# A change to a kernel

A Trainium2 kernel in Tile for eight cores. Each change is traced through the code before it is run; then its result is given, and at the end why.

## The reference

~~~python
import numpy as np
import jax
import jax.numpy as jnp
def _softmax(x, axis=-1):
    return jax.nn.softmax(x, axis=axis)
def _gelu(x):
    return jax.nn.gelu(x, approximate=True)
def _silu(x):
    return jax.nn.silu(x)
def _sigmoid(x):
    return jax.nn.sigmoid(x)
def _layernorm(x, axis=-1, eps=1e-05):
    m = jnp.mean(x, axis=axis, keepdims=True)
    v = jnp.var(x, axis=axis, keepdims=True)
    return (x - m) / jnp.sqrt(v + eps)
def _scatter_add(tgt, idx, src, axis=0):
    return tgt.at[idx].add(src)
def _segment_sum(src, seg, n):
    return jax.ops.segment_sum(src, seg, n)
kernel_name = 'mk_adaln_ffn_d1_seqx_r8_a5725b'
def setup_float32(seed: int=0):
    np.random.seed(seed)
    _w = jnp.asarray
    def _rec_inputs():
        import jax
        import jax.numpy as jnp
        _rk = jax.random.key(0)
        x = -0.000125 + 0.9999 * jax.random.normal(jax.random.fold_in(_rk, 1), (32, 128, 128), jnp.float32)
        _lenS = 128 - jax.random.randint(jax.random.fold_in(_rk, 7), (32,), 0, max(1, 128 // 4) + 1, jnp.int32)
        _lenS2 = 128 - jax.random.randint(jax.random.fold_in(_rk, 8), (32,), 0, max(1, 128 // 4) + 1, jnp.int32)
        cond_1024 = -0.00493535 + 1.00056 * jax.random.normal(jax.random.fold_in(_rk, 11), (32, 128), jnp.float32)
        return (x, cond_1024)
    x, cond_1024 = _rec_inputs()
    def _L0_cond_setup():
        import jax, jax.numpy as jnp
        import numpy as np
        import math
        N, T, D, H = (64, 64, 128, 128)
        key = jax.random.key(0)
        k1, k2, k3, k4 = jax.random.split(key, 4)
        x = jax.random.normal(k1, (N, T, D), dtype=jnp.float32)
        h0 = jax.random.normal(k2, (N, H), dtype=jnp.float32)
        Wx = jax.random.normal(k3, (D, 4 * H), dtype=jnp.float32) / math.sqrt(D)
        Wh = jax.random.normal(k4, (H, 4 * H), dtype=jnp.float32) / math.sqrt(H)
        b = jnp.zeros((4 * H,), dtype=jnp.float32)
        return {'x': x, 'h0': h0, 'Wx': Wx, 'Wh': Wh, 'b': b}
    _L0_cond_all = _L0_cond_setup()
    _L0_cond_in = {k: v for k, v in _L0_cond_all.items() if k in ('Wx', 'Wh', 'b')}
    del _L0_cond_all
    def _L0_ffn_setup():
        import jax, jax.numpy as jnp
        import numpy as np
        D, H, O, E, TOPK = (128, 512, 128, 8, 2)
        B, S = (4, 128)
        key = jax.random.key(0)
        ks = jax.random.split(key, 12)
        std = 0.02
        return {'hidden_states': jax.random.normal(ks[0], (B, S, D), dtype=jnp.float32), 'norm_weight': jnp.ones((D,), dtype=jnp.float32), 'router_w': jax.random.normal(ks[1], (E, D), dtype=jnp.float32) * std, 'sw1': jax.random.normal(ks[2], (D, H), dtype=jnp.float32) * (1.0 / np.sqrt(D)), 'sb1': jnp.zeros((H,), dtype=jnp.float32), 'sw2': jax.random.normal(ks[3], (H, O), dtype=jnp.float32) * (1.0 / np.sqrt(H)), 'sb2': jnp.zeros((O,), dtype=jnp.float32), 'ew1': jax.random.normal(ks[4], (E, D, H), dtype=jnp.float32) * (1.0 / np.sqrt(D)), 'eb1': jnp.zeros((E, H), dtype=jnp.float32), 'ew2': jax.random.normal(ks[5], (E, H, O), dtype=jnp.float32) * (1.0 / np.sqrt(H)), 'eb2': jnp.zeros((E, O), dtype=jnp.float32)}
    _L0_ffn_all = _L0_ffn_setup()
    _L0_ffn_in = {k: v for k, v in _L0_ffn_all.items() if k in ('norm_weight', 'router_w', 'sw1', 'sb1', 'sw2', 'sb2', 'ew1', 'eb1', 'ew2', 'eb2')}
    del _L0_ffn_all
    return {'x': x, 'cond_1024': cond_1024, 'L0_cond_Wx': _L0_cond_in['Wx'], 'L0_cond_Wh': _L0_cond_in['Wh'], 'L0_cond_b': _L0_cond_in['b'], 'L0_ffn_norm_weight': _L0_ffn_in['norm_weight'], 'L0_ffn_router_w': _L0_ffn_in['router_w'], 'L0_ffn_sw1': _L0_ffn_in['sw1'], 'L0_ffn_sb1': _L0_ffn_in['sb1'], 'L0_ffn_sw2': _L0_ffn_in['sw2'], 'L0_ffn_sb2': _L0_ffn_in['sb2'], 'L0_ffn_ew1': _L0_ffn_in['ew1'], 'L0_ffn_eb1': _L0_ffn_in['eb1'], 'L0_ffn_ew2': _L0_ffn_in['ew2'], 'L0_ffn_eb2': _L0_ffn_in['eb2']}
def reference_float32(x, cond_1024, L0_cond_Wx, L0_cond_Wh, L0_cond_b, L0_ffn_norm_weight, L0_ffn_router_w, L0_ffn_sw1, L0_ffn_sb1, L0_ffn_sw2, L0_ffn_sb2, L0_ffn_ew1, L0_ffn_eb1, L0_ffn_ew2, L0_ffn_eb2):
    import jax
    import jax.numpy as jnp
    def _L0_cond_ref(x, h0, Wx, Wh, b):
        import jax, jax.numpy as jnp
        import numpy as np
        import math
        N, T, D, H = (64, 64, 128, 128)
        Hdim = h0.shape[1]
        c0 = jnp.zeros_like(h0)
        xW = jnp.einsum('ntd,dk->tnk', x, Wx) + b
        def step(carry, xw_t):
            prev_h, prev_c = carry
            a = xw_t + prev_h @ Wh
            i = jax.nn.sigmoid(a[:, :Hdim])
            f = jax.nn.sigmoid(a[:, Hdim:2 * Hdim])
            o = jax.nn.sigmoid(a[:, 2 * Hdim:3 * Hdim])
            g = jnp.tanh(a[:, 3 * Hdim:])
            next_c = f * prev_c + i * g
            next_h = o * jnp.tanh(next_c)
            return ((next_h, next_c), next_h)
        _, hs = jax.lax.scan(step, (h0, c0), xW)
        return jnp.transpose(hs, (1, 0, 2))
    def _L0_ffn_ref(hidden_states, norm_weight, router_w, sw1, sb1, sw2, sb2, ew1, eb1, ew2, eb2):
        import jax, jax.numpy as jnp
        import numpy as np
        D, H, O, E, TOPK = (128, 512, 128, 8, 2)
        B, S = (4, 128)
        b, s, d = hidden_states.shape
        var = jnp.mean(jnp.square(hidden_states), axis=-1, keepdims=True)
        normed = hidden_states * jax.lax.rsqrt(var + 1e-08) * norm_weight
        shared = jnp.maximum(normed @ sw1 + sb1, 0.0) @ sw2 + sb2
        flat = normed.reshape(-1, d)
        T = flat.shape[0]
        probs = jax.nn.sigmoid(flat @ router_w.T)
        scores, idx = jax.lax.top_k(probs, TOPK)
        w = scores / (jnp.sum(scores, axis=-1, keepdims=True) + 1e-06)
        comb = jnp.zeros((T, E), dtype=flat.dtype)
        comb = comb.at[jnp.arange(T)[:, None], idx].add(w)
        h = jnp.maximum(jnp.einsum('td,edh->teh', flat, ew1) + eb1[None, :, :], 0.0)
        eo = jnp.einsum('teh,eho->teo', h, ew2) + eb2[None, :, :]
        routed = jnp.einsum('teo,te->to', eo, comb)
        return shared + routed.reshape(b, s, -1)
    x = x + _L0_ffn_ref(_L0_cond_ref(x, cond_1024, L0_cond_Wx, L0_cond_Wh, L0_cond_b), L0_ffn_norm_weight, L0_ffn_router_w, L0_ffn_sw1, L0_ffn_sb1, L0_ffn_sw2, L0_ffn_sb2, L0_ffn_ew1, L0_ffn_eb1, L0_ffn_ew2, L0_ffn_eb2)
    return x
_drawn_inputs = setup_float32
def setup_float32(seed=0):
    import zlib
    import numpy as np
    out = dict(_drawn_inputs(seed))
    spreads = {'L0_cond_b': (0.0, 0.1),
     'L0_ffn_norm_weight': (1.0, 0.2),
     'L0_ffn_sb1': (0.0, 0.1),
     'L0_ffn_sb2': (0.0, 0.1),
     'L0_ffn_eb1': (0.0, 0.1),
     'L0_ffn_eb2': (0.0, 0.1)}
    factors = {}
    for name, (base, spread) in spreads.items():
        noise = np.random.default_rng([zlib.crc32(name.encode()), seed]).standard_normal(out[name].shape)
        drawn = base * np.exp(spread * noise) if base else spread * noise
        out[name] = jnp.asarray(drawn.astype(out[name].dtype))
    for name, factor in factors.items():
        out[name] = (out[name] * factor).astype(out[name].dtype)
    return out
def setup_inputs():
    return {k: jnp.asarray(v).astype(jnp.bfloat16) for k, v in setup_float32(0).items()}
def reference(**inputs):
    out = reference_float32(**{k: v.astype(jnp.float32) for k, v in inputs.items()})
    return jax.tree.map(lambda v: v.astype(jnp.bfloat16), out)
~~~

## The kernel

This version passes the check below. Lines that stand in the diff are not repeated here, as marked.

~~~python
import numpy as np
import ml_dtypes
import concourse.bass as bass
from concourse import mybir
from concourse.kernels.custom_comms.mesh import tile_mesh_allgather_device
ACT = mybir.ActivationFunctionType
# ... lines 7 to 18 stand in the diff
def kernel(tc, ins, outs):
    nc = tc.nc
    x, out = ins["x"], outs[0]
# ... lines 22 to 54 stand in the diff
        w2 = cp.tile([128, E + 1, C, D], BF16, name="w2")
        sp.dma_start(out=w2[:, 0:E], in_=ins["L0_ffn_ew2"][:, :, :].rearrange("e (p c) o -> p e c o", c=C))
        sp.dma_start(out=w2[:, E], in_=ins["L0_ffn_sw2"][:, :].rearrange("(p c) o -> p c o", c=C))
        b1b = cp.tile([128, E + 1, C], BF16, name="b1b")
        sp.dma_start(out=b1b[:, 0:E], in_=ins["L0_ffn_eb1"][:, :].rearrange("e (p c) -> p e c", c=C))
        sp.dma_start(out=b1b[:, E], in_=ins["L0_ffn_sb1"][:].rearrange("(p c) -> p c", c=C))
        b2 = cp.tile([E + 1, D], BF16, name="b2")
        sp.dma_start(out=b2[0:E, :], in_=ins["L0_ffn_eb2"][:, :])
        sp.dma_start(out=b2[E:E + 1, :], in_=ins["L0_ffn_sb2"][:].rearrange("(a o) -> a o", a=1))
        rw = cp.tile([E, D], BF16, name="rw")
# ... lines 65 to 112 stand in the diff
                if i >= len(blocks):
                    return []
                s0, n = GROUPS[g]
                R = n * B
                k0, m = blocks[i]
                bank = pg.tile([128, 4, KB, R], F32, name=f"bank{g}")
                banks[g, i] = bank
# ... lines 120 to 140 stand in the diff
            for i, (k0, m) in enumerate(blocks):
                todo = [xpart(g, i + 1) for g in range(len(GROUPS))]
# ... lines 143 to 251 stand in the diff
                lo = W - 1 + L
                hf = hnat[g][:, :, lo:lo + L * (n - 1) + 1:L]
                nxt = [(s0, n - 1, hsave[g][:, :, 1:n], csave[g][:, :, 1:n], 0)]
                if g + 1 < len(GROUPS):
                    nxt.append((s0 + n - 1, 1, hsave[g + 1][:, :, 0:1], csave[g + 1][:, :, 0:1], n - 1))
                for d0, m, hs, cs, o0 in nxt:
                    pool.tensor_tensor(diff[:, 0, :, d0:d0 + m], hf[:, :, o0:o0 + m], hs, ALU.subtract)
                    pool.tensor_tensor(diff[:, 1, :, d0:d0 + m], cfin[g][:, :, o0:o0 + m], cs, ALU.subtract)
            dfl = diff[:].rearrange("p a b s -> p (a b s)")
            good = cp.tile([128, 2 * B * NB], BF16, name="good")
            pool.tensor_tensor(dfl, dfl, dfl, ALU.mult)
            pool.tensor_scalar(good[:], dfl, TOL * TOL, None, ALU.is_le)
            cnt = pm.tile([1, 2 * B * NB], F32, name="cnt", tag="m")
            pe.matmul(cnt[:], ones[:, 0:1], good[:], start=True, stop=True)
            tot = cp.tile([1, 1], F32, name="tot")
# ... lines 267 to 296 stand in the diff
~~~

## The check

Each version is built for the chip and then run in the instruction-level simulator with its race detector on. The run must end, and the outputs must be finite and agree with the reference within bounds. A version can fail by a data race, a semaphore race, a deadlock, NaN or inf, wrong values, a read of memory that it has not written, or a refusal by the build. The simulator fills memory that was never written with NaN and refuses most reads of bytes that still belong to an earlier tile. Tile gives a tile its slot at its first write; tiles of one tag take their slots in the order in which the code first writes them, while other ready work may be reordered; a deadlock over slots is found when the kernel is built. The race detector takes semaphore waits and drains, with what follows from them, as order. Queue order serves between TensorE's matmuls and transposes, except in the row-tile case below; on another engine it does not order a compute instruction's write after an earlier compute instruction's read, whatever the distance. It also counts as data races, when nothing orders them, two engines on one PSUM bank and 32-partition quadrant, reads included; two matmuls from different row tiles of one tiling mode into one bank and quadrant; and two Pool instructions in which different Q7 cores both read or both write the same 16 partitions, the cores being counted from each operand's start partition. A wait on an engine's compute instruction covers its earlier compute instructions. Most reads of SBUF or PSUM bytes last written under another tensor's name are refused, padding included.

## Change 1, to the kernel above

~~~diff
--- before.py
+++ after.py
@@ -7,12 +7,13 @@
 ALU = mybir.AluOpType
 F32, BF16, F16, I32 = mybir.dt.float32, mybir.dt.bfloat16, mybir.dt.float16, mybir.dt.int32
 B, T = 4, 128
-W, L, S = 24, 4, 26
-GROUPS = [(0, 9), (9, 9), (18, 8)]
+W, L, S = 24, 8, 13
+GROUPS = [(0, 5), (5, 4), (9, 4)]
 N = W + L
 TP = W + L * S
-TOL = 2.0 ** -8
+TOL = 2.0 ** -9
 E, H, D, C = 8, 512, 128, 4
+J = 4
 def input_shard_spec():
     cores = ("core_a", "core_b", "hbm")
     return {"x": (cores, None, None), "cond_1024": (cores, None)}
@@ -22,33 +23,33 @@
     pe, act, dve, pool, sp = nc.tensor, nc.scalar, nc.vector, nc.gpsimd, nc.sync
     with tc.sbuf_pool(name="const", bufs=1) as cp, \
             tc.sbuf_pool(name="work", bufs=3) as wp, \
-            tc.sbuf_pool(name="h1p", bufs=3) as hp:
+            tc.sbuf_pool(name="h1p", bufs=3) as hp, \
+            tc.psum_pool(name="pm", bufs=2) as pm:
         act.preload_act_table_set("sigmoid_and_others")
-        xN = cp.tile([128, B, D], BF16, name="xN")
-        sp.dma_start(out=xN[:], in_=x[:, :, :].rearrange("b t d -> t b d"))
+        xr = cp.tile([128, J, D], BF16, name="xr")
+        sp.dma_start(out=xr[:].rearrange("p j d -> p (j d)"),
+                     in_=x[:, :, :].flatten().rearrange("(p f) -> p f", p=128))
+        wx = cp.tile([128, 512], BF16, name="wx")
+        act.dma_start(out=wx[:], in_=ins["L0_cond_Wx"][:, :])
         ident_d = nc.inline_tensor(np.eye(128, dtype=ml_dtypes.bfloat16), name="ident")
         ident = cp.tile([128, 128], BF16, name="identity")
         sp.dma_start(out=ident[:], in_=ident_d[:, :])
-        wx = cp.tile([128, 512], BF16, name="wx")
-        act.dma_start(out=wx[:], in_=ins["L0_cond_Wx"][:, :])
         wh = cp.tile([128, 512], BF16, name="wh")
         act.dma_start(out=wh[:], in_=ins["L0_cond_Wh"][:, :])
         RM = max(n for _, n in GROUPS) * B
         KB = 512 // (4 * RM)
         selv = np.zeros((4, 4, KB * RM), np.float32)
-        selv[0, 0] = 0.5
-        selv[1, 1] = 0.5
-        selv[2, 3] = 0.5
-        selv[3, 2] = 1.0
+        for row, slot in enumerate((0, 1, 3, 2)):
+            selv[row, slot] = 1.0
         sel_d = nc.inline_tensor(selv.reshape(4, -1).astype(ml_dtypes.bfloat16), name="sel")
         sel = cp.tile([128, 4, KB, RM], BF16, name="sel_t")
         brow = cp.tile([128, 128], BF16, name="brow")
         pool.memset(sel[:], 0.0)
         pool.memset(brow[:], 0.0)
         sp.dma_start(out=sel[0:4].rearrange("p g k r -> p (g k r)"), in_=sel_d[:, :])
-        sp.dma_start(out=brow[0:4, :], in_=ins["L0_cond_b"][:].rearrange("(g d) -> g d", g=4))
+        act.dma_start(out=brow[0:4, :], in_=ins["L0_cond_b"][:].rearrange("(g d) -> g d", g=4))
         cond = cp.tile([B, D], BF16, name="cond")
-        act.dma_start(out=cond[:], in_=ins["cond_1024"][:, :])
+        sp.dma_start(out=cond[:], in_=ins["cond_1024"][:, :])
         w1 = cp.tile([128, E + 1, H], BF16, name="w1")
         sp.dma_start(out=w1[:, 0:E, :], in_=ins["L0_ffn_ew1"][:, :, :].rearrange("e d h -> d e h"))
         sp.dma_start(out=w1[:, E, :], in_=ins["L0_ffn_sw1"][:, :])
@@ -65,48 +66,19 @@
         sp.dma_start(out=rw[:], in_=ins["L0_ffn_router_w"][:, :])
         nwb = cp.tile([128, 1], BF16, name="nwb")
         sp.dma_start(out=nwb[:], in_=ins["L0_ffn_norm_weight"][:].rearrange("(p a) -> p a", a=1))
-        wxs = cp.tile([128, 512], BF16, name="wxs")
-        dve.tensor_scalar(wxs[:, 0:384], wx[:, 0:384], 0.5, None, ALU.mult)
-        dve.tensor_copy(wxs[:, 384:512], wx[:, 384:512])
-        whs = cp.tile([128, 512], BF16, name="whs")
-        dve.tensor_scalar(whs[:, 0:384], wh[:, 0:384], 0.25, None, ALU.mult)
-        dve.tensor_scalar(whs[:, 384:512], wh[:, 384:512], 0.5, None, ALU.mult)
         gcol = [slice(0, 128), slice(128, 256), slice(384, 512), slice(256, 384)]
         xT = cp.tile([128, B, TP], BF16, name="xT")
         if TP > T:
             pool.memset(xT[:, :, T:TP], 0.0)
+        hq = cp.tile([128, J, B, T // J], F16, name="hq")
         hnat, hsave, csave, cfin = [], [], [], []
-        for g, (s0, n) in enumerate(GROUPS):
-            hnat.append(cp.tile([128, B, L * (n - 1) + N], F16, name=f"hnat{g}"))
-            hsave.append(cp.tile([128, B, n], F16, name=f"hsave{g}"))
-            csave.append(cp.tile([128, B, n], F32, name=f"csave{g}"))
-        def cell(bank4, hrhs, c_in, out_h, tag, R, shape):
-            for g in range(4):
-                pe.matmul(bank4(g, g + 1), whs[:, gcol[g]], hrhs, start=False, stop=True, skip_group_check=True)
-            nst = wp.tile([128, 4, R], F32, name=f"st{tag}")
-            act.activation(c_in[:, 0:3, :], bank4(0, 3), ACT.Tanh)
-            og = wp.tile([128, R], F32, name=f"og{tag}")
-            act.activation(og[:], bank4(3, 4), ACT.Tanh)
-            pr = wp.tile([128, 2, R], F32, name=f"pr{tag}")
-            dve.scalar_tensor_tensor(pr[:], c_in[:, 0:2, :], 1.0, c_in[:, 2:4, :], ALU.add, ALU.mult)
-            dve.scalar_tensor_tensor(nst[:, 3, :], pr[:, 1, :], 0.5, pr[:, 0, :], ALU.mult, ALU.add)
-            tcell = wp.tile([128, R], F32, name=f"tc{tag}")
-            act.activation(tcell[:], nst[:, 3, :], ACT.Tanh, scale=0.5)
-            dve.scalar_tensor_tensor(out_h, shape(og[:]), 1.0, shape(tcell[:]), ALU.add, ALU.mult)
-            return nst
-        with tc.psum_pool(name="px", bufs=1) as px, tc.psum_pool(name="pg", bufs=2) as pg:
-            xps = px.tile([128, B, T], BF16, name="xps", tag="m")
-            for b in range(B):
-                pe.transpose(xps[:, b, :], xN[:, b, :], ident[:])
-            dve.tensor_copy(xT[:, :, 0:T], xps[:])
-            cps = px.tile([128, B], BF16, name="cps", tag="m")
+        with tc.psum_pool(name="pg", bufs=2) as pg:
+            for j in range(J):
+                xps = pm.tile([128, 128], BF16, name="xps", tag="m")
+                pe.transpose(xps[:], xr[:, j, :], ident[:])
+                dve.tensor_copy(xT[:, :, j:T:J], xps[:].rearrange("d (b q) -> d b q", b=B))
+            cps = pm.tile([128, B], BF16, name="cps", tag="m")
             pe.transpose(cps[:], cond[:], ident[0:B, 0:B])
-            h0 = cp.tile([128, B], F16, name="h0")
-            dve.tensor_scalar(h0[:], cps[:], 2.0, None, ALU.mult)
-            rps = px.tile([128, E], BF16, name="rps", tag="m")
-            pe.transpose(rps[:], rw[:], ident[0:E, 0:E])
-            rT = cp.tile([128, E], BF16, name="rT")
-            dve.tensor_copy(rT[:], rps[:])
             banks = {}
             blocks = [(k0, min(KB, N - k0)) for k0 in range(0, N, KB)]
             def xpart(g, i):
@@ -120,21 +92,33 @@
                 base = xT[:, 0:B, L * s0 + k0:L * s0 + k0 + m]
                 rhs = bass.AP(base.tensor, base.offset, [base.ap[0], [1, m], [TP, B], [L, n]])
                 def xm(q):
-                    pe.matmul(bank[:, q, 0:m, :], wxs[:, gcol[q]], rhs, start=(q == 0), stop=False,
+                    pe.matmul(bank[:, q, 0:m, :], wx[:, gcol[q]], rhs, start=(q == 0), stop=False,
                               skip_group_check=True)
                 def bm(q):
                     pe.matmul(bank[:, q, 0:m, :], brow[:], sel[:, q, 0:m, 0:R], start=False, stop=False,
                               skip_group_check=True)
                 return [(f, q) for q in range(4) for f in (xm, bm)]
-            sts, hprev = [], []
+            def bs(a):
+                return a.rearrange("p (b s) -> p b s", b=B)
+            gates, cells, hprev, cprev = [], [], [], []
             for g, (s0, n) in enumerate(GROUPS):
-                st = wp.tile([128, 4, n * B], F32, name=f"st{g}")
-                dve.memset(st[:, 3, :], 0.0)
-                sts.append(st)
+                R = n * B
+                hnat.append(cp.tile([128, B, L * (n - 1) + N], F16, name=f"hnat{g}"))
+                hsave.append(cp.tile([128, B, n], F16, name=f"hsave{g}"))
+                csave.append(cp.tile([128, B, n], F32, name=f"csave{g}"))
+                gates.append([cp.tile([128, 2, R, 2], F32, name=f"gate{g}_{u}") for u in range(2)])
+                cells.append([cp.tile([128, R, 2], F32, name=f"cell{g}_{u}") for u in range(2)])
+                for u in range(2):
+                    dve.memset(gates[g][u][:], 0.0)
+                c0 = wp.tile([128, R, 2], F32, name=f"c{g}")
+                dve.memset(c0[:], 0.0)
+                cprev.append(c0)
                 hz = cp.tile([128, B, n], F16, name=f"hz{g}")
                 pool.memset(hz[:], 0.0)
                 if g == 0:
-                    dve.tensor_copy(hz[:, :, 0], h0[:])
+                    dve.tensor_copy(hz[:, :, 0], cps[:])
+                    hz0 = cp.tile([128, B], F16, name="hz0")
+                    dve.tensor_copy(hz0[:], cps[:])
                 hprev.append(hz[:])
                 for f, q in xpart(g, 0):
                     f(q)
@@ -143,109 +127,135 @@
                 for kk in range(m):
                     k = k0 + kk
                     for g, (s0, n) in enumerate(GROUPS):
+                        R = n * B
                         bank = banks[g, i]
                         hv = hnat[g][:, :, k:k + L * (n - 1) + 1:L]
+                        gt, cl = gates[g][k % 2], cells[g][k % 2]
                         with tc.high_priority(offset=300):
-                            sts[g] = cell(lambda a, z: (bank[:, a, kk, :] if z == a + 1 else bank[:, a:z, kk, :]),
-                                          hprev[g], sts[g], hv, g, n * B,
-                                          lambda a: a.rearrange("p (b s) -> p b s", b=B))
-                        hprev[g] = hv
+                            for q in range(4):
+                                pe.matmul(bank[:, q, kk, :], wh[:, gcol[q]], hprev[g], start=False, stop=True,
+                                          skip_group_check=True)
+                            act.activation(gt[:, :, :, 1], bank[:, 0:2, kk, :], ACT.Sigmoid)
+                            act.activation(cl[:, :, 0], bank[:, 2, kk, :], ACT.Tanh)
+                            og = wp.tile([128, R], F32, name=f"og{g}")
+                            act.activation(og[:], bank[:, 3, kk, :], ACT.Sigmoid)
+                            dve.tensor_tensor(cl[:, :, 1], gt[:, 1, :, 1], cprev[g][:, :, 1], ALU.mult)
+                            cn = wp.tile([128, R, 2], F32, name=f"c{g}")
+                            dve.tensor_tensor_scan(cn[:].rearrange("p r u -> p (r u)"),
+                                                   gt[:, 0].rearrange("p r u -> p (r u)"),
+                                                   cl[:].rearrange("p r u -> p (r u)"), 0.0, ALU.mult, ALU.add)
+                            tcell = wp.tile([128, R], F32, name=f"tc{g}")
+                            act.activation(tcell[:], cn[:, :, 1], ACT.Tanh)
+                            dve.tensor_tensor(hv, bs(og[:]), bs(tcell[:]), ALU.mult)
+                        hprev[g], cprev[g] = hv, cn
                         td = todo[g]
                         for f, q in td[len(td) * kk // m:len(td) * (kk + 1) // m]:
                             f(q)
                         if k == W - 1:
                             pool.tensor_copy(hsave[g][:], hv)
-                            pool.tensor_copy(csave[g][:], sts[g][:, 3, :].rearrange("p (b s) -> p b s", b=B))
+                            pool.tensor_copy(csave[g][:], bs(cn[:, :, 1]))
+                        if k == W - 1 and g == 0:
+                            for j in range(J):
+                                pool.tensor_copy(hq[:, j, :, 0:W // J], hnat[0][:, :, j:W:J])
+                        if k >= W:
+                            q0 = (L * s0 + k) // J
+                            pool.tensor_copy(hq[:, k % J, :, q0:q0 + L // J * (n - 1) + 1:L // J], hv)
             for g, (s0, n) in enumerate(GROUPS):
-                cfin.append(sts[g][:, 3, :].rearrange("p (b s) -> p b s", b=B))
-        b1 = cp.tile([128, E + 1, C], F32, name="b1")
-        pool.tensor_copy(b1[:], b1b[:])
-        nws = cp.tile([128, 1], F32, name="nws")
-        pool.tensor_scalar(nws[:], nwb[:], float(np.sqrt(128.0)), None, ALU.mult)
-        ones = cp.tile([128, 128], BF16, name="ones")
-        pool.memset(ones[:], 1.0)
-        mhalf = cp.tile([128, 4], F32, name="mhalf")
-        pool.memset(mhalf[:], -0.5)
-        res = cp.tile([128, B, D], BF16, name="res")
-        def ffn(pieces, tag, pz, po, pm):
-            sq = cp.tile([128, B, T], BF16, name=f"sq{tag}")
-            for lo, hi, src in pieces:
-                dve.tensor_tensor(sq[:, :, lo:hi], src, src, ALU.mult)
-            sps = pm.tile([128, 4], F32, name="sps", tag="m")
-            for j in range(4):
-                pe.matmul(sps[:, j:j + 1], sq[:, j, :], ones[:, 0:1], start=True, stop=True)
-            ssum = cp.tile([128, 4], F32, name=f"ssum{tag}")
-            dve.tensor_scalar(ssum[:], sps[:], 128 * 4e-8, None, ALU.add)
-            rtok = cp.tile([128, 4], F32, name=f"rtok{tag}")
-            pool.tensor_tensor(rtok[:], ssum[:], mhalf[:], ALU.pow)
-            rtok16 = cp.tile([128, 4], F16, name=f"rtok16{tag}")
-            pool.tensor_copy(rtok16[:], rtok[:])
-            rs = pm.tile([128, B, T], F32, name="rs", tag="m")
-            for j in range(4):
-                pe.matmul(rs[:, j, :], rtok16[:, j:j + 1].broadcast_to([128, 128]), ident[:],
-                          start=True, stop=True)
-            hn = cp.tile([128, B, T], F16, name=f"hn{tag}")
-            for lo, hi, src in pieces:
-                dve.scalar_tensor_tensor(hn[:, :, lo:hi], src, nws[:], rs[:, :, lo:hi], ALU.mult, ALU.mult)
-            hnf = hn[:].rearrange("p b t -> p (b t)")
-            lps = pm.tile([128, 4, E], F32, name="lps", tag="m")
-            for j in range(4):
-                pe.matmul(lps[:, j, :], hn[:, j, :], rT[:], start=True, stop=True)
-            prob = cp.tile([128, 4, E], F32, name=f"prob{tag}")
-            act.activation(prob[:], lps[:], ACT.Sigmoid)
-            m8 = cp.tile([128, 4, 8], F32, name=f"m8{tag}")
-            for j in range(4):
-                dve.max(m8[:, j, :], prob[:, j, :])
-            den = cp.tile([128, 4], F32, name=f"den{tag}")
-            dve.scalar_tensor_tensor(den[:], m8[:, :, 0], 1e-6, m8[:, :, 1], ALU.add, ALU.add)
-            rden = cp.tile([128, 4], F32, name=f"rden{tag}")
-            dve.reciprocal(rden[:], den[:])
-            dve.memset(m8[:, :, 2:8], -1.0)
-            rest = cp.tile([128, 4, E], F32, name=f"rest{tag}")
-            for j in range(4):
-                dve.match_replace(rest[:, j, :], m8[:, j, :], prob[:, j, :], 0.0)
-            comb = cp.tile([128, 4, E], F32, name=f"comb{tag}")
-            dve.tensor_tensor(comb[:], prob[:], rest[:], ALU.subtract)
-            dve.tensor_tensor(comb[:], comb[:], rden[:].unsqueeze(2).broadcast_to([128, 4, E]), ALU.mult)
-            comb9 = cp.tile([128, 4, E + 1], BF16, name=f"comb9{tag}")
-            dve.memset(comb9[:, :, E:E + 1], 1.0)
-            dve.tensor_copy(comb9[:, :, 0:E], comb[:])
-            cT = pm.tile([E + 1, 512], BF16, name="cT", tag="m")
-            for j in range(4):
-                pe.transpose(cT[:, 128 * j:128 * j + 128], comb9[:, j, :], ident[:])
-            combT = cp.tile([E + 1, 512], BF16, name=f"combT{tag}")
-            dve.tensor_copy(combT[:], cT[:])
-            acc = cp.tile([128, 4, D], F32, name=f"acc{tag}")
-            for e in range(E + 1):
-                h1 = hp.tile([128, C, 512], BF16, name="h1")
-                for c in range(C):
-                    z = pz.tile([128, 512], F32, name="z")
-                    pe.matmul(z[:], w1[:, e, c::C], hnf, start=True, stop=True)
-                    if c != 3:
-                        act.activation(h1[:, c, :], z[:], ACT.Relu, bias=b1[:, e, c:c + 1])
-                    else:
-                        dve.tensor_scalar(h1[:, c, :], z[:], b1[:, e, c:c + 1], 0.0, ALU.add, ALU.max)
-                o = po.tile([128, 4, D], F32, name="o")
-                for j in range(4):
+                cfin.append(bs(cprev[g][:, :, 1]))
+            rps = pm.tile([128, E], BF16, name="rps", tag="m")
+            pe.transpose(rps[:], rw[:], ident[0:E, 0:E])
+            rT = cp.tile([128, E], BF16, name="rT")
+            dve.tensor_copy(rT[:], rps[:])
+            b1 = cp.tile([128, E + 1, C], F32, name="b1")
+            pool.tensor_copy(b1[:], b1b[:])
+            nws = cp.tile([128, 1], F32, name="nws")
+            pool.tensor_scalar(nws[:], nwb[:], float(np.sqrt(128.0)), None, ALU.mult)
+            ones = cp.tile([128, 128], BF16, name="ones")
+            pool.memset(ones[:], 1.0)
+            mhalf = cp.tile([128, 2], F32, name="mhalf")
+            pool.memset(mhalf[:], -0.5)
+            res = cp.tile([128, J, D], BF16, name="res")
+            def norm_router(pr, t=""):
+                t = t + str(pr)
+                hsrc = hq[:, 2 * pr:2 * pr + 2].rearrange("p j b q -> p (j b q)")
+                sq = cp.tile([128, 256], BF16, name="sq" + t)
+                dve.tensor_tensor(sq[:], hsrc, hsrc, ALU.mult)
+                sps = pm.tile([128, 2], F32, name="sps", tag="m")
+                for j in range(2):
+                    pe.matmul(sps[:, j:j + 1], sq[:, 128 * j:128 * j + 128], ones[:, 0:1], start=True, stop=True)
+                ssum = cp.tile([128, 2], F32, name="ssum" + t)
+                dve.tensor_scalar(ssum[:], sps[:], 128 * 1e-8, None, ALU.add)
+                rtok = cp.tile([128, 2], F16, name="rtok" + t)
+                pool.tensor_tensor(rtok[:], ssum[:], mhalf[:], ALU.pow)
+                rs = pm.tile([128, 256], F32, name="rs", tag="m")
+                for j in range(2):
+                    pe.matmul(rs[:, 128 * j:128 * j + 128], rtok[:, j:j + 1].broadcast_to([128, 128]), ident[:],
+                              start=True, stop=True)
+                hn = cp.tile([128, 256], F16, name="hn" + t)
+                dve.scalar_tensor_tensor(hn[:], hsrc, nws[:], rs[:], ALU.mult, ALU.mult)
+                lps = pm.tile([128, 2, E], F32, name="lps", tag="m")
+                for j in range(2):
+                    pe.matmul(lps[:, j, :], hn[:, 128 * j:128 * j + 128], rT[:], start=True, stop=True)
+                prob = cp.tile([128, 2, E], F32, name="prob" + t)
+                act.activation(prob[:], lps[:], ACT.Sigmoid)
+                m8 = cp.tile([128, 2, 8], F32, name="m8" + t)
+                for j in range(2):
+                    dve.max(m8[:, j, :], prob[:, j, :])
+                den = cp.tile([128, 2], F32, name="den" + t)
+                dve.scalar_tensor_tensor(den[:], m8[:, :, 0], 1e-6, m8[:, :, 1], ALU.add, ALU.add)
+                rden = cp.tile([128, 2], F32, name="rden" + t)
+                dve.reciprocal(rden[:], den[:])
+                dve.memset(m8[:, :, 2:8], -1.0)
+                rest = cp.tile([128, 2, E], F32, name="rest" + t)
+                for j in range(2):
+                    dve.match_replace(rest[:, j, :], m8[:, j, :], prob[:, j, :], 0.0)
+                comb = cp.tile([128, 2, E], F32, name="comb" + t)
+                dve.tensor_tensor(comb[:], prob[:], rest[:], ALU.subtract)
+                dve.tensor_tensor(comb[:], comb[:], rden[:].unsqueeze(2).broadcast_to([128, 2, E]), ALU.mult)
+                comb9 = cp.tile([128, 2, E + 1], BF16, name="comb9" + t)
+                dve.memset(comb9[:, :, E:E + 1], 1.0)
+                dve.tensor_copy(comb9[:, :, 0:E], comb[:])
+                cT = pm.tile([E + 1, 256], BF16, name="cT", tag="m")
+                for j in range(2):
+                    pe.transpose(cT[:, 128 * j:128 * j + 128], comb9[:, j, :], ident[:])
+                combT = cp.tile([E + 1, 256], BF16, name="combT" + t)
+                dve.tensor_copy(combT[:], cT[:])
+                return hn, comb, combT
+            nr = [norm_router(0), norm_router(1)]
+        def ffn(pr, hn, comb, combT, pz, po, t=""):
+            acc = cp.tile([128, 2, D], F32, name=f"acc{t}{pr}")
+            order = [E] + list(range(E))
+            for ei, e in enumerate(order):
+                h1 = hp.tile([128, C, 256], BF16, name="h1")
+                for cc in range(2):
+                    z = pz.tile([128, 2, 256], F32, name="z")
+                    for u in range(2):
+                        c = 2 * cc + u
+                        pe.matmul(z[:, u, :], w1[:, e, c::C], hn[:], start=True, stop=True)
+                    for u in range(2):
+                        c = 2 * cc + u
+                        if c < 2 or (c == 2 and ei % 3 != 2):
+                            act.activation(h1[:, c, :], z[:, u, :], ACT.Relu, bias=b1[:, e, c:c + 1])
+                        else:
+                            dve.tensor_scalar(h1[:, c, :], z[:, u, :], b1[:, e, c:c + 1], 0.0, ALU.add, ALU.max)
+                o = po.tile([128, 2, D], F32, name="o")
+                for j in range(2):
                     cols = slice(128 * j, 128 * j + 128)
-                    if e == E:
-                        pe.matmul(o[:, j, :], combT[:, cols], b2[:], start=True, stop=False)
                     for c in range(C):
-                        pe.matmul(o[:, j, :], h1[:, c, cols], w2[:, e, c, :], start=(c == 0 and e != E),
-                                  stop=(c == C - 1))
+                        pe.matmul(o[:, j, :], h1[:, c, cols], w2[:, e, c, :], start=(c == 0),
+                                  stop=(c == C - 1 and e != order[-1]))
+                    if e == order[-1]:
+                        pe.matmul(o[:, j, :], combT[:, cols], b2[:], start=False, stop=True)
                 if e == E:
-                    dve.tensor_tensor(res[:], o[:], acc[:], ALU.add)
+                    dve.tensor_tensor(acc[:], o[:], xr[:, 2 * pr:2 * pr + 2, :], ALU.add)
                 else:
-                    for j in range(4):
-                        dve.scalar_tensor_tensor(acc[:, j, :], o[:, j, :], comb[:, j, e:e + 1],
-                                                 xN[:, j, :] if e == 0 else acc[:, j, :], ALU.mult, ALU.add)
-        pieces = []
-        for g, (s0, n) in enumerate(GROUPS):
-            lo = 0 if g == 0 else L * s0 + W
-            hi = min(T, L * (s0 + n) + W)
-            pieces.append((lo, hi, hnat[g][:, :, lo - L * s0:hi - L * s0]))
-        with tc.psum_pool(name="pz", bufs=4) as pz, tc.psum_pool(name="po", bufs=2) as po, \
-                tc.psum_pool(name="pm", bufs=2) as pm:
+                    for j in range(2):
+                        dst = res[:, 2 * pr + j, :] if e == order[-1] else acc[:, j, :]
+                        dve.scalar_tensor_tensor(dst, o[:, j, :], comb[:, j, e:e + 1], acc[:, j, :],
+                                                 ALU.mult, ALU.add)
+        with tc.psum_pool(name="pz", bufs=4) as pz, tc.psum_pool(name="po", bufs=2) as po:
+            for pr in range(2):
+                ffn(pr, *nr[pr], pz, po)
             NB = S - 1
             diff = cp.tile([128, 2, B, NB], F32, name="diff")
             for g, (s0, n) in enumerate(GROUPS):
@@ -267,30 +277,36 @@
             dve.reduce_sum(tot[:], cnt[:], axis=mybir.AxisListType.X)
             flag = cp.tile([1, 1], I32, name="flag")
             dve.tensor_scalar(flag[:], tot[:], float(128 * 2 * B * NB) - 0.5, None, ALU.is_lt)
-            ffn(pieces, "", pz, po, pm)
             _, (bad,) = nc.values_load_multi_w_load_instructions(flag[0:1, 0:1], min_val=0, max_val=1)
             with tc.If(bad > 0):
-                hseq = cp.tile([128, T, B], F16, name="hseq")
                 hst = cp.tile([128, B], F16, name="hst")
-                cst = cp.tile([128, 4, B], F32, name="cst")
-                dve.tensor_copy(hst[:], h0[:])
-                dve.memset(cst[:, 3, :], 0.0)
-                with tc.For_i(0, T, 1) as t:
-                    bk = pm.tile([128, 4, B], F32, name="bk", tag="m")
-                    pe.matmul(bk[:], brow[:], sel[:, :, 0, 0:B], start=True, stop=False, skip_group_check=True)
-                    for q in range(4):
-                        pe.matmul(bk[:, q, :], wxs[:, gcol[q]], xT[:, :, bass.ds(t, 1)], start=False, stop=False,
-                                  skip_group_check=True)
-                    nst = cell(lambda a, z: (bk[:, a, :] if z == a + 1 else bk[:, a:z, :]),
-                               hst[:], cst, hst[:], "f", B, lambda a: a)
-                    dve.tensor_copy(cst[:, 3, :], nst[:, 3, :])
-                    pool.tensor_copy(hseq[:, bass.ds(t, 1), :].rearrange("p a b -> p (a b)"), hst[:])
-                ffn([(0, T, hseq[:].rearrange("p t b -> p b t"))], "f", pz, po, pm)
-        every = cp.tile([128, 8, B, D], BF16, name="every")
-        tile_mesh_allgather_device(tc, every[:].rearrange("p r j d -> p r (j d)"),
-                                   res[:].rearrange("p j d -> p (j d)"), "R p f -> S p R f",
+                cst = cp.tile([128, B], F32, name="cst")
+                dve.tensor_copy(hst[:], hz0[:])
+                dve.memset(cst[:], 0.0)
+                with tc.For_i(0, T // J, 1) as q:
+                    for j in range(J):
+                        bk = pm.tile([128, 4, B], F32, name="bk", tag="m")
+                        pe.matmul(bk[:], brow[:], sel[:, :, 0, 0:B], start=True, stop=False, skip_group_check=True)
+                        for a in range(4):
+                            pe.matmul(bk[:, a, :], wx[:, gcol[a]], xT[:, :, bass.ds(q * J + j, 1)], start=False,
+                                      stop=False, skip_group_check=True)
+                            pe.matmul(bk[:, a, :], wh[:, gcol[a]], hst[:], start=False, stop=True,
+                                      skip_group_check=True)
+                        sg = wp.tile([128, 4, B], F32, name="sgf")
+                        act.activation(sg[:], bk[:], ACT.Sigmoid)
+                        gg = wp.tile([128, B], F32, name="ggf")
+                        act.activation(gg[:], bk[:, 2, :], ACT.Tanh)
+                        dve.tensor_tensor(gg[:], gg[:], sg[:, 0, :], ALU.mult)
+                        dve.tensor_tensor(cst[:], cst[:], sg[:, 1, :], ALU.mult)
+                        dve.tensor_tensor(cst[:], cst[:], gg[:], ALU.add)
+                        act.activation(gg[:], cst[:], ACT.Tanh)
+                        dve.tensor_tensor(hst[:], gg[:], sg[:, 3, :], ALU.mult)
+                        pool.tensor_copy(hq[:, j, :, bass.ds(q, 1)].rearrange("p b a -> p (b a)"), hst[:])
+                for pr in range(2):
+                    ffn(pr, *norm_router(pr, "f"), pz, po, "f")
+        every = cp.tile([128, 8, J * D], BF16, name="every")
+        tile_mesh_allgather_device(tc, every[:], res[:].rearrange("p j d -> p (j d)"), "R p f -> S p R f",
                                    replica_groups=[list(range(8))])
-        o4 = out[:, :, :].rearrange("g t d -> t g d")
-        ev = every[:].rearrange("p r j d -> p (r j) d")
-        for q, eng in enumerate((sp, act)):
-            eng.dma_start(out=o4[:, 16 * q:16 * q + 16], in_=ev[:, 16 * q:16 * q + 16])
+        of = out[:, :, :].flatten().rearrange("(r p f) -> p r f", r=8, p=128)
+        for u, eng in enumerate((sp, act)):
+            eng.dma_start(out=of[:, 4 * u:4 * u + 4], in_=every[:, 4 * u:4 * u + 4])
~~~

### Trace

1. The hunks in order:
 - Constants: `W, L, S = 24, 8, 13`, three new `GROUPS`, `TOL` halved, `J = 4`.
 - Loads: `xr` replaces `xN`, with four tokens per partition. `pm` (2 banks) is opened at the outside. `sel` holds plain ones, and two DMAs change queue.
 - Setup: `wxs`, `whs`, `h0`, `px` and `cell` go; `hq` is added. `xps` and `cps` move to `pm` tag "m".
 - Recurrence: sigmoid gates in `gate{g}_{u}`, `cell{g}_{u}`, a scan into `c{g}`, copies into `hq`.
 - `norm_router` handles two `j` per call. `ffn` has halves, packed `z` banks, order `[E, 0..7]`, and the `b2` matmul moved.
 - Fallback loop, gather and stores take the new token order.

2. Constants. N = 32 and TP = 24 + 104 = 128 = T, so no tail memset is needed. The groups sum to 13. RM = 20, KB = 512 // 80 = 6, and blocks start at 0, 6, …, 30, the last with m = 2. The largest `xT` column read is 8·12 + 31 = 127. This is in bounds.

3. PSUM. During the recurrence, `pg` has three names with 2 slots each, 6 banks, plus `pm` 2, which is 8. `bank0` is 4·6·20·4 = 1920 bytes. Later there are 4 `z` + 2 `o` + 2 `pm` = 8, and `z` is 2·256·4 = 2048 bytes, one bank. The space holds.

4. Token layout. `"(p f) -> p f"` puts flat tokens 4p..4p+3 on partition p, so p = 32b + t//4 and j = t % 4. The transpose gives columns (b q), and `xT[:, :, j:T:J]` takes 32 columns per b. Tokens land at t = 4q + j. Slots follow `gcol` = i, f, g, o. Bias rows i, f, o, g go to slots 0, 1, 3, 2, which agrees.

5. Accumulation bits. `start=(q == 0)` on the first `xm` clears the bank's bits. `bm(0)` adds; `xm(1)` finds clear bits and overwrites, then `bm(1)` adds. The recurrent matmul with `start=False` adds to set bits. This is the behaviour the Trainium skill states on its PSUM page: without first_mm, a matmul adds where the bit is set and overwrites where it is clear.

6. Scan. Does the interleaved scan give the cell state? `gt[:, 0]` reads 0, i, 0, i, … and `cl` reads g, f·c, …. At u = 0 the state is 0·state + g = g; at u = 1 it is i·g + f·c. The zeros come from `dve.memset(gates[g][u][:], 0.0)`, and nothing writes `[..., 0]` afterwards. `c0` is zeroed whole. The state is right and every read is of written data. Slots of `c{g}`: three, each tile needed one step on, so no cycle forms.

7. `hnat` and `hq`. Step k writes k + 8s. At k = 23 positions 0..23 were last written by s = 0, so `hnat[0][:, :, j:W:J]` (six items) is the exact prefix. For k = 24, g = 0: q0 = 6, entries 6, 8, …, 14. For k = 31, g = 2: q0 = 25, the slice ends at 32, entries 25..31. Times 24..127 are each written once, so `hq` is complete before `sq` reads it. Overwriting `hnat` does not touch `hprev`: the step k and k−1 columns differ modulo 8.

8. Agreement test. `hsave` holds time 8s + 23, and the previous segment's end is 8(s−1) + 31, the same time. `diff` gets 12 boundaries: 4 + 1, 3 + 1, 3. Halving `TOL` fits the states no longer being doubled. If the flag rises, the fallback runs instead.

9. `pm` order: four `xps`, `cps`, `rps`, then `sps`, `rs`, `lps`, `cT` twice, then `cnt`. Each reader precedes the need for its slot two tiles later. `cps` is read by two DVE copies before `rps`'s successor. No deadlock is visible.

10. `norm_router`. `hsrc` flattens (j b q) to 256, matching partition (b q) of `xr`. The scale is √128·(Σh² + 128e-8)^-0.5, equal to the reference with undoubled h. `scalar_tensor_tensor` has a single PSUM input, `rs`. Legal.

11. Packed `z`. For cc = 1, column block 2 is usually read by ScalarE and block 3 by VectorE, in one bank. The Trainium skill's PSUM page counts two engines reading the same bank and quadrant as a collision. Is it ordered? Tile serializes any same-bank pair of two engines within a tensor, and `z` is one tile, so the two reads are ordered. The second `start=True` clears only bits, and the first half is already final.

12. `ffn` output, first trip. ei = 0, e = E = 8: four matmuls over c, `stop` at c = 3, then `acc = o + xr`. The shared expert has weight 1, without `sb2`. Middle trip, e = 3: `acc = o*comb[3] + acc`, correct without bias.

13. Last trip, e = 7 = `order[-1]`. After the four matmuls, `pe.matmul(o[:, j, :], combT[:, cols], b2[:], start=False, stop=True)` adds the whole bias Σ comb_e·eb2_e + sb2 to `o`; column E of `comb9` is 1. Is it then added with weight 1? The branch taken is the `else`: `dve.scalar_tensor_tensor(dst, o[:, j, :], comb[:, j, e:e + 1], acc[:, j, :], ALU.mult, ALU.add)` with e = 7. So the bias is multiplied by `comb[:, j, 7]`. In the old code the bias matmul sat at e == E, whose result was added unscaled.

14. Size of the error. `comb[7]` is zero for tokens that do not choose expert 7, about three in four, and roughly a half for the rest. `sb2` and `eb2` have spread 0.1, so the bias is about 0.1·√1.5 ≈ 0.12 per element. Most tokens lose all of it, against outputs of order 1 to 2. That is several percent, far above bf16 rounding. The biases are not zero, since `spreads` sets both to 0.1. The fallback calls the same `ffn`, so it would not cure it.

15. Gather and store. `res` is [p, j, d] with 512 elements per partition, and `"(r p f) -> p r f"` with r = 8 gives 512 per piece. The two stores cover r = 0..3 and 4..7. The layout matches `xr`.

16. Weighing. The schedule, space, slots and bank sharing close on the printed lines. The scaled bias is certain on every schedule and is finite. The forecast is a run that ends with wrong values; the remaining doubt is the width of the unprinted bounds.

Verdict before the run: it gives wrong values (chance of passing: 5 in 100).

### Result

The version gave wrong values.

~~~text
AssertionError: relative error 8.737066e-02 > 2e-2
assert 0.08737065534920635 < 0.02
~~~

## Trying a fix

Step 13 found this fault: the bias product joins `o` in the trip e = 7 and is scaled by `comb[:, j, 7]`. The error 0.0874 against the bound 0.02 fits step 14's estimate. The repair adds it in the unscaled trip e = E = 8.

~~~diff
--- before.py
+++ after.py
@@ -244,6 +244,6 @@
                     for c in range(C):
                         pe.matmul(o[:, j, :], h1[:, c, cols], w2[:, e, c, :], start=(c == 0),
-                                  stop=(c == C - 1 and e != order[-1]))
-                    if e == order[-1]:
+                                  stop=(c == C - 1 and e != E))
+                    if e == E:
                         pe.matmul(o[:, j, :], combT[:, cols], b2[:], start=False, stop=True)
                 if e == E:
~~~

The bias now enters `acc` with weight 1, together with the shared expert and `xr`; trips 0 to 7 scale only expert outputs. `combT` is finished before `ffn` is called, and the matmul follows c = 3 without a start, so it accumulates. No tile or slot is added, and the fallback uses the same `ffn`. The remaining doubt is a smaller value error that the bias error hid. Chance of passing: 93 in 100.

The patched version passed the check.

The run confirms the cure in the simulator; the patched version was not run on a chip. It adds no wait beyond what the data needs, but gives up the bias matmul's late place: the first trip's `o` now needs `combT`, which the change had left to the last. The fallback shares `ffn`, so no second place needs mending, though the result does not show whether that branch ran.

## Why change 1 failed

The rule comes from the reference and the code: `routed` already weights each `eb2` row by `comb`, and `shared` holds `sb2` with weight 1, so the product of `combT` and `b2` must enter the sum unscaled. Before the change it opened the group of `e == E`, whose `o` went into `res` by a plain add. A chip would compute the same wrong sum.

The trace in hindsight. The forecast was right, by the real cause; steps 13 and 14 decided it. Step 14's estimate recounts: √(0.1² + about 0.5·0.1²) ≈ 0.12, and several percent fits the measured error.

Step 11 rests on Tile ordering same-bank accesses within one tensor. The `z` lines are unchanged in the patched version, which passed, and that bears the step out for the simulator. Step 16's doubt about the width of the bounds is settled by the message. The patched run showed no second fault.

To carry over. When a bias matmul accumulating in PSUM is moved to another pass of a weighted sum over experts, follow that pass's `o` to its evacuation and check whether a per-token weight multiplies it there.
